# A change to a kernel

A Trainium2 kernel in raw Bass. Each change is traced through the code before it is run; then its result is given, and at the end why.

## The inputs

From the reference program:

~~~python
kernel_name = 'mk_audio_tower_d1_tok_aud1d768_r4_af593a'
~~~

The reference program's inputs, by name, type and shape:

~~~text
x: float32 [4, 120000]
L0_tok_cw0: float32 [128, 1, 10]
L0_tok_cb0: float32 [128]
L0_tok_gw0: float32 [128]
L0_tok_gb0: float32 [128]
L0_tok_cw1: float32 [128, 128, 3]
L0_tok_cb1: float32 [128]
L0_tok_gw1: float32 [128]
L0_tok_gb1: float32 [128]
L0_tok_cw2: float32 [128, 128, 3]
L0_tok_cb2: float32 [128]
L0_tok_gw2: float32 [128]
L0_tok_gb2: float32 [128]
L0_tok_cw3: float32 [128, 128, 3]
L0_tok_cb3: float32 [128]
L0_tok_gw3: float32 [128]
L0_tok_gb3: float32 [128]
L0_tok_cw4: float32 [128, 128, 3]
L0_tok_cb4: float32 [128]
L0_tok_gw4: float32 [128]
L0_tok_gb4: float32 [128]
L0_tok_cw5: float32 [128, 128, 2]
L0_tok_cb5: float32 [128]
L0_tok_gw5: float32 [128]
L0_tok_gb5: float32 [128]
L0_tok_pw: float32 [192, 128]
L0_tok_pb: float32 [192]
L0_attn_W_Q: float32 [12, 192, 64]
L0_attn_b_Q: float32 [12, 64]
L0_attn_W_K: float32 [12, 192, 64]
L0_attn_b_K: float32 [12, 64]
L0_attn_W_V: float32 [12, 192, 64]
L0_attn_b_V: float32 [12, 64]
L0_attn_W_O: float32 [12, 64, 192]
L0_attn_b_O: float32 [192]
L0_ffn_gate_w: float32 [192, 8]
L0_ffn_gate_b: float32 [8]
L0_ffn_w1: float32 [8, 192, 768]
L0_ffn_b1: float32 [8, 768]
L0_ffn_w2: float32 [8, 768, 192]
L0_ffn_b2: float32 [8, 192]
~~~

## The kernel

This version passes the check below. Parts that the changes do not touch are left out, as marked.

~~~python
from contextlib import ExitStack
import numpy as np
import concourse.bass as bass
from concourse import mybir
BATCH, SAMPLES = 4, 120000
COLS, PITCH = 125, 126
ROWS = [192, 96, 48, 24, 12, 6]
CONV_LAYERS, CH, GROUP = 6, 128, 4
TAPS0, STRIDE0 = 10, 5
PER_COL = SAMPLES // COLS
SUB, NBLK = 6, 32
WIN = STRIDE0 * (SUB - 1) + TAPS0
WSCALE = 64.0
BLK_STEP = SUB * STRIDE0
D, HEADS, DH, EXPERTS, FF = 192, 12, 64, 8, 768
# ... lines 16 to 19 left out
TT = -(-TOK // 128)
# ... lines 21 to 26 left out
SCALE = DH ** -0.5
MASKED = -1.0e5
ACT_ENGINE, DVE_ENGINE = "act", "dve"
def tile_rows(i):
    return LASTM if i == TT - 1 else 128
def tower_jobs():
    jobs = []
    t = 0
    for j in range(8):
        jobs += [("conv0", (j, i), (ACT_ENGINE,)) for i in range(3)]
        while t < ROWS[1] // 8 and min(16 * t + 16, ROWS[0] - 1) // 24 <= j - 1:
            jobs.append(("conv", (1, 8 * t, (4, 4)), (ACT_ENGINE,)))
            t += 1
    while t < ROWS[1] // 8 - 1:
        jobs.append(("conv", (1, 8 * t, (4, 4)), (ACT_ENGINE,)))
        t += 1
    jobs += [("conv", (1, r, (4,)), (ACT_ENGINE,)) for r in (ROWS[1] - 8, ROWS[1] - 4)]
    jobs.append(("group", (1,), (DVE_ENGINE,)))
    for layer in range(2, CONV_LAYERS):
        r = 0
        while r < ROWS[layer]:
            cut = (3, 3) if layer == 5 else (2, 2) if r == 0 else (4, 4) if ROWS[layer] - r > 8 else (4,)
            jobs.append(("conv", (layer, r, cut), (ACT_ENGINE,)))
            r += sum(cut)
# ... lines 51 to 60 stand in the diff
def pair_jobs(last):
    jobs = []
    for k in range(STEPS):
        ahead = k + 2
        if ahead < STEPS:
            jobs.append(("s", (ahead,), (ACT_ENGINE,)))
        elif ahead == STEPS + 1 and not last:
# ... lines 68 to 81 stand in the diff
    return [("xt", (0,), (DVE_ENGINE,)), ("xt", (1,), (DVE_ENGINE,)), ("gram", (), (DVE_ENGINE,)),
            ("taps", (), (DVE_ENGINE,)), ("chan", (), (DVE_ENGINE,)), ("group", (0,), (DVE_ENGINE,))]
def post_jobs():
    jobs = [("wo", (0,), (DVE_ENGINE,)), ("wo", (1,), (DVE_ENGINE,))]
    xt0, xt1, gram, taps, chan, group = samples_jobs()
    jobs += [xt0, xt1, gram, ("tr", (0,), (DVE_ENGINE,)), ("tr", (1,), (ACT_ENGINE,)), taps,
             chan, ("gate", (), (DVE_ENGINE,)), group]
    return jobs
def setup_jobs():
    jobs = [("cwt", (l,), (DVE_ENGINE,)) for l in range(1, CONV_LAYERS)]
    jobs += [("cw0t", (), (ACT_ENGINE,)), ("pwt", (), (ACT_ENGINE,))] + samples_jobs()
    return jobs + [("pad", (), (ACT_ENGINE,))] * (-len(jobs) % 4)
SETUP, TOWER, PAIR, LAST_PAIR, POST, MOE = range(6)
JOBS = {SETUP: setup_jobs(), TOWER: tower_jobs(), PAIR: pair_jobs(False), LAST_PAIR: pair_jobs(True),
        POST: post_jobs()}
def ring_length(phase):
    return sum(job[0] != "z" for job in JOBS[phase])
while (ring_length(TOWER) + ring_length(LAST_PAIR) + ring_length(POST)) % 4:
    JOBS[POST].append(("pad", (), (DVE_ENGINE,)))
assert ring_length(SETUP) % 4 == 0 and ring_length(PAIR) % 4 == 0
PHASES = (SETUP, TOWER, PAIR, LAST_PAIR, POST)
def ring_positions(phase):
    positions, r, of_pt = [], 0, {}
    for kind, args, _ in JOBS[phase]:
        if kind == "z":
            positions.append(of_pt[args])
            continue
        if kind == "pt":
            of_pt[args] = r
        positions.append(r)
        r += 1
    return positions
RING = {f: ring_positions(f) for f in PHASES}
# ... lines 115 to 119 left out
    return sum(engine in job[2] for job in JOBS[phase])
# ... lines 121 to 127 left out
COUNTS = {
    "ps_full": tuple(len(JOBS[f]) for f in PHASES),
    "act_freed": tuple(readers(f, ACT_ENGINE) for f in PHASES),
    "dve_freed": tuple(readers(f, DVE_ENGINE) for f in PHASES),
# ... lines 132 to 163 left out
def at(sem, phase, k, b=None, pr=None):
# ... lines 165 to 176 left out
def act_order(phase):
    order, held = [], None
    for n, (kind, args, who) in enumerate(JOBS[phase]):
        if ACT_ENGINE not in who:
            continue
        if kind == "s" and phase in (PAIR, LAST_PAIR):
            if held is not None:
                order.append(held)
            held = n
            continue
        order.append(n)
        if kind == "z" and held is not None:
            order.append(held)
# ... lines 190 to 193 left out
def freed(phase, engine, n):
    if engine == ACT_ENGINE and phase in (PAIR, LAST_PAIR):
        return ACT_ORDER[phase].index(n) + 1
    return sum(engine in job[2] for job in JOBS[phase][:n + 1])
def norm_chunk_of(layer, row):
    before = sum(len(NORM_CHUNKS[i]) for i in range(1, layer))
# ... lines 200 to 206 left out
def exp_done(phase, k):
    if k < 2 and phase != TOWER:
        return k - 1
    return freed(phase, ACT_ENGINE, job_index(phase, "s", (k,)))
def transposed_before(phase, k):
    if k < 0:
        return job_index(PAIR, "pt", (k + STEPS,)) + 1 - len(JOBS[PAIR])
    return job_index(phase, "pt", (k,)) + 1
def audio_tower(nc, ins, out):
    fp32, fp16, bf16, i32 = mybir.dt.float32, mybir.dt.float16, mybir.dt.bfloat16, mybir.dt.int32
# ... lines 217 to 221 left out
    with ctx:
# ... lines 223 to 227 left out
        ident_h = sb("ident_h", [128, 128], fp16)
# ... lines 229 to 231 left out
        cwt = [None] + [sb(f"cwt{l}", [CH, 2, 2 if l == 5 else 3, CH], fp16) for l in range(1, CONV_LAYERS)]
        cw0t = sb("cw0t", [3 * WIN, SUB, CH], fp16)
# ... lines 234 to 253 left out
        w0_parts = sb("w0_parts", [128, 2, 3, 128], fp16)
        w1_high = sb("w1_high", [128, 3, 128], fp16)
        w1_low = sb("w1_low", [128, 3, 128], fp16)
# ... lines 257 to 276 left out
        xstack = sb("xstack", [PITCH, NBLK, 3 * WIN], fp16)
        xt = sb("xt", [3 * WIN, NBLK, PITCH], fp16)
# ... lines 279 to 285 left out
        Y2, Y3, Y4, Y5 = Y1, H0 + 49 * PITCH, 30 * PITCH, H0 + 80 * PITCH
        ys = [None, rows_at(H0, 1), rows_at(Y2, 2), rows_at(Y3, 3), rows_at(Y4, 4), rows_at(Y5, 5)]
        hs = []
        for l, first in enumerate((0, 0, H0, 0, H0)):
            both = rows_at(first, l).bitcast(fp16)
            n = (ROWS[l] + 1) * PITCH
            hs.append((both[:, 0:n], both[:, n:2 * n]))
        cursor = [0]
        def take(n):
            a = arena[:, cursor[0]:cursor[0] + n]
            cursor[0] += n
            return a
        h5t = take(TOK)
        h = take(TT * D).rearrange("p (t d) -> p t d", d=D)
        xn = take(TT * D).rearrange("p (t d) -> p t d", d=D)
        xn_parts = take(TT * D).bitcast(fp16).rearrange("p (t a d) -> p t a d", t=TT, a=3)
        xt_parts = take(3 * TOK // 2).bitcast(fp16).rearrange("p (a t) -> p a t", a=3)
        xnt0 = take(TT * 128)
        xnt1 = take(TT * 128)
        zt = take(PAIRS * TT * 128).rearrange("p (a t) -> p a t", a=PAIRS)
        heads_first = cursor[0]
        q_full, k_full = take(TOK), take(TOK)
        q_parts = take(TOK).bitcast(fp16).rearrange("p (a t) -> p a t", a=2)
# ... lines 309 to 317 stand in the diff
        cwn = [None] + [take((2 if l == 5 else 3) * CH) for l in range(1, CONV_LAYERS)]
        cw0pad = take(SUB * 3 * WIN // 2).bitcast(fp16).rearrange("p (m k) -> p m k", m=SUB)
        pwn = take(2 * CH).rearrange("p (a c) -> p a c", a=2)
        cursor[0] = ARENA - EXPERTS * (FF + PAIRS * D + D)
        assert cursor[0] >= attention_end
        w1b = take(EXPERTS * FF).rearrange("p (e f) -> p e f", e=EXPERTS)
        w2 = take(EXPERTS * PAIRS * D).rearrange("p (e c d) -> p e c d", e=EXPERTS, c=FF // 128)
        b2 = take(EXPERTS * D).rearrange("p (e d) -> p e d", e=EXPERTS)
        cursor[0] = 0
        rows_of_tokens = take(TILES * ROW).rearrange("p (t r) -> p t r", r=ROW)
        before = take(128)
        ones = take(128)
        rank = take(TILES * EXPERTS).rearrange("p (t e) -> p t e", e=EXPERTS)
        per_tile = take(TILES * EXPERTS)
        running = take(TILES * EXPERTS)
        segment = take(TILES * EXPERTS)
        edges = take(TILES)
        counts = take(EXPERTS)
        ntiles = take(EXPERTS)
        tiles_end = take(EXPERTS)
        base = take(EXPERTS)
        slots_f = take(TILES)
# ... lines 340 to 349 left out
        for _ in range(2):
            xtile.append(take(D))
            rest.append(take(D + 1))
            xe0.append(take(128))
            xe1.append(take(128))
            hid.append(take(FF))
            hidt.append(take(FF).rearrange("p (c t) -> p c t", c=FF // 128))
            out_tile.append(take(D))
        assert cursor[0] <= ARENA - EXPERTS * (FF + PAIRS * D + D), cursor[0]
        ps = ctx.enter_context(nc.psum_tensor("ps", [128, 8 * 512], fp32))
        def slot(n):
            return ps[:, (n % 4) * 1024:(n % 4 + 1) * 1024]
        def bank(n, i):
            return ps[:, (n % 4) * 1024 + 512 * i:(n % 4) * 1024 + 512 * i + 512]
        S = {name: sem(name) for name in COUNTS}
# ... lines 365 to 387 left out
        def wait(eng, name, phase, k, b=None, pr=None):
            assert at(name, phase, k, 0, 0) > 0, (name, phase, k)
            eng.wait_ge(S[name], at(name, phase, k, b, pr))
# ... lines 391 to 403 left out
        def _(sp):
# ... lines 405 to 423 left out
            for n, name in enumerate("QKV"):
                for hh in range(2):
                    load(bqkv[DH * hh:DH * hh + DH, n, :],
                         ins[f"L0_attn_b_{name}"].rearrange("(a h) m -> h m a", h=2)[hh, :, :])
# ... lines 428 to 437 left out
            def stack_heads(phase, b, pr=None):
                wait(sp, "parts_ready", phase, 1, b, pr)
                for hh in range(2):
                    if hh == 1 and phase == PAIR:
                        wait(sp, "ps_full", phase, job_index(phase, "s", (STEPS - 1,)) + 1, b, pr)
                    rows = slice(DH * hh, DH * hh + DH)
                    for part in range(2):
                        half = slice(DH * part, DH * part + DH)
                        sp.dma_start(q_stack[half, hh, :], q_parts[rows, part, :]
                                     ).then_inc(S[f"head{hh}_stacked"], 16)
                        sp.dma_start(k_stack[half, hh, :, :], k_parts[rows, :, :]
                                     ).then_inc(S[f"head{hh}_stacked"], 16)
# ... lines 450 to 539 left out
        def _(pool):
# ... lines 541 to 564 left out
            const(g.memset(wscale_col[:, :], WSCALE))
# ... lines 566 to 572 left out
            def split_weights(phase, b=None, pr=None):
# ... lines 574 to 577 left out
                g.tensor_tensor(w0_parts[:, 0, :, :], wqkv0[:, :, :], times, ALU.mult)
                g.tensor_tensor(w1_high[:, :, :], wqkv1[:, :, :], times, ALU.mult)
                g.tensor_tensor(wqkv0[:, :, :], wqkv0[:, :, :], times, ALU.mult)
                g.tensor_tensor(wqkv1[:, :, :], wqkv1[:, :, :], times, ALU.mult).then_inc(S["w_step"], 1)
                wait(pool, "w_step", phase, 1, b, pr)
                g.tensor_tensor(w0_parts[:, 1, :, :], wqkv0[:, :, :], w0_parts[:, 0, :, :], ALU.subtract)
                g.tensor_tensor(w1_low[0:D1, :, :], wqkv1[0:D1, :, :], w1_high[0:D1, :, :], ALU.subtract
# ... lines 585 to 588 left out
            def split_next(b, pr):
                wait(pool, "head1_stacked", PAIR, 0, b, pr)
                once = ones_col[:, :].to_broadcast([128, TOK])
                for kind, full, parts in (("q", q_full, q_parts), ("k", k_full, k_parts)):
                    wait(pool, "act_freed", PAIR, freed(PAIR, ACT_ENGINE, job_index(PAIR, kind, ())), b, pr)
                    g.tensor_tensor(parts[:, 0, :], full, once, ALU.mult).then_inc(S[f"{kind}_high"], 1)
                    wait(pool, f"{kind}_high", PAIR, 1, b, pr)
                    last = g.tensor_tensor(parts[:, 1, :], full, parts[:, 0, :], ALU.subtract)
# ... lines 597 to 601 left out
            with pool.Fori(0, BATCH) as b:
                def low_parts(layer):
                    for unit in SPLITS:
                        if unit[0] == layer and low_engine(*unit) == "pool":
                            wait(pool, "hi_done", TOWER, SPLITS.index(unit) + 1, b)
                            src, high, low = split_views(*unit)
                            g.tensor_tensor(low, src, high, ALU.subtract).then_inc(S["lo_pool"], 1)
# ... lines 609 to 658 left out
            def scatter_out(i, par):
# ... lines 660 to 662 left out
                g.tensor_tensor(carry[:, par:par + 1], ones_col[:, :], ones_col[:, :], ALU.mult
# ... lines 664 to 674 left out
        def _(act):
# ... lines 676 to 680 left out
            for g, n, kind, args in jobs_of(SETUP):
                wait(act, "ps_full", SETUP, n + 1)
                if kind == "cw0t":
                    src = bank(g, 0).bitcast(fp16)[0:3 * WIN, 0:SUB * CH].rearrange("p (m c) -> p m c", m=SUB)
                    a.activation(cw0f[:, :], bank(g, 1)[0:TAPS0, 0:CH], ACT.Copy)
                    a.activation(cw0t[:, :, :], src, ACT.Copy).then_inc(S["act_freed"], 1)
                elif kind == "pwt":
                    a.activation(pwt[:, :], bank(g, 0)[:, 0:D], ACT.Copy).then_inc(S["act_freed"], 1)
                else:
                    a.activation(spare[:, n + 10:n + 11], bank(g, 0)[:, 0:1], ACT.Copy).then_inc(S["act_freed"], 1)
            def normalise(layer, b):
                wait(act, "affine_ready", TOWER, layer, b)
                r = 0
                for rows in NORM_CHUNKS[layer]:
# ... lines 695 to 699 left out
                    a.activation(dst, src, ACT.Gelu_apprx_tanh, bias=affine[:, 1:2], scale=affine[:, 0:1]
                                 ).then_inc(S["norm_done"], 1)
                    r += rows
            def attention_job(phase, g, n, kind, args, b, pr=None):
                if kind == "s":
                    (k,) = args
                    i, k_ = TILE_ORDER[k % TT], k % STEPS
                    m = tile_rows(i)
                    if phase != TOWER:
                        wait(act, "ps_full", phase, transposed_before(phase, k - PROBS), b, pr)
                    wait(act, "smax_done", phase, k + 1 if phase == TOWER else k - 1, b, pr)
                    a.activation(prob[k % PROBS][0:m, 0:128 * i + m], slot(g)[0:m, 0:128 * i + m], ACT.Exp,
                                 bias=nmax[0:m, k_:k_ + 1]).then_inc(S["act_freed"], 1)
                    return
                wait(act, "ps_full", phase, n + 1, b, pr)
                if kind in ("q", "k"):
                    if phase == PAIR:
                        wait(act, "parts_ready", phase, 0, b, pr)
                    dst, w = (q_parts, 0) if kind == "q" else (k_parts, 1)
                    src = slot(g).rearrange("p (k n) -> p k n", k=2)[:, :, 0:TOK // 2]
                    bias = bqkv[:, w, 0:1] if phase == TOWER else bqkv[:, w, bass.ds(pr + 1, 1)]
                    full = q_full if kind == "q" else k_full
                    unscale = (SCALE if kind == "q" else 1.0) / WSCALE
                    if phase == TOWER:
                        a.activation(dst[:, 0, :].rearrange("p (k n) -> p k n", k=2), src, ACT.Identity, bias=bias,
                                     scale=unscale)
                    a.activation(full.rearrange("p (k n) -> p k n", k=2), src, ACT.Identity, bias=bias,
# ... lines 727 to 745 stand in the diff
                    i, hh = TILE_ORDER[k % TT], k // TT
                    m = tile_rows(i)
                    wait(act, "dve_freed", phase, freed(phase, DVE_ENGINE, n), b, pr)
                    a.activation(z[0:m, i, DH * hh:DH * hh + DH], slot(g)[0:m, Z_AT:Z_AT + DH], ACT.Copy,
                                 scale=rinv[0:m, k:k + 1]).then_inc(S["act_freed"], 1)
            act.wait_ge(params_loaded, 16 * n_dmas[params_loaded])
            act.wait_ge(q_bias_scaled, 1)
            with act.Fori(0, BATCH) as b:
                layer = 0
                for g, n, kind, args in jobs_of(TOWER):
                    if kind == "conv":
                        if args[0] > 1 and args[1] == 0:
                            normalise(args[0] - 1, b)
                        layer, r, cut = args
                        wait(act, "ps_full", TOWER, n + 1, b)
                        rows = cut[0]
                        dst = ys[layer][:, r * PITCH:(r + sum(cut)) * PITCH]
                        src = slot(g).rearrange("p (k n) -> p k n", k=2)[:, 0:len(cut), 0:rows * PITCH]
                        a.activation(dst.rearrange("p (k n) -> p k n", k=len(cut)), src, ACT.Identity,
                                     scale=1.0 / WSCALE).then_inc(S["act_freed"], 1)
                    elif kind == "conv0":
                        j, i = args
# ... lines 768 to 779 left out
                        src = slot(g).rearrange("p (m n) -> p m n", m=2)[:, :, 0:4 * PITCH]
                        a.activation(stage[:, piece % STAGES, :].rearrange("p (m n) -> p m n", m=2), src,
                                     ACT.Gelu_apprx_tanh,
                                     bias=affine[:, 1:2], scale=affine[:, 0:1]).then_inc(S["act_freed"], 1)
                    elif kind in ("q", "k", "v", "s"):
                        attention_job(TOWER, g, n, kind, args, b)
                    else:
# ... lines 787 to 791 left out
                        a.activation(xt_parts[:, args[0], :], bank(g, 0).bitcast(fp16)[:, 0:TOK], ACT.Copy
                                     ).then_inc(S["act_freed"], 1)
# ... lines 794 to 798 left out
                for g, n, kind, args in jobs_of(POST):
                    wait(act, "ps_full", POST, n + 1, b)
                    a.activation(xnt1[0:D1, 0:TOK], slot(g)[0:D1, 0:TOK], ACT.Copy).then_inc(S["act_freed"], 1)
            def take_hidden(j, par):
                act.wait_ge(hid_full, j + 1)
                src = slot(1 + par).rearrange("p (k n) -> p k n", k=2)[:, :, 0:FF // 2]
                a.activation(hid[par].rearrange("p (k n) -> p k n", k=2), src, ACT.Gelu).then_inc(hid_taken, 1)
            def take_hidt_end(j, par):
                act.wait_ge(hidt_full, j + 1)
                a.activation(hidt[par][:, 4:6, :], bank(1 + par, 1)[:, 0:256].rearrange("p (c t) -> p c t", c=2),
                             ACT.Copy).then_inc(hidt_taken_act, 1)
# ... lines 810 to 817 left out
        def _(dve):
# ... lines 819 to 842 left out
            step(v.tensor_scalar(cw0s[:, :], cw0n[:, :], WSCALE, None, ALU.mult))
# ... lines 844 to 847 left out
            for m in range(SUB):
                o = STRIDE0 * m
                v.tensor_copy(cw0pad[:, m, WIN + o:WIN + o + TAPS0], cw0pad[:, m, o:o + TAPS0])
                last = v.tensor_tensor(cw0pad[:, m, 2 * WIN + o:2 * WIN + o + TAPS0], cw0s[:, :],
                                       cw0pad[:, m, o:o + TAPS0], ALU.subtract)
            last.then_inc(cw0_stacked, 1)
            for n, (kind, args, who) in enumerate(JOBS[SETUP]):
# ... lines 855 to 860 left out
                step(v.tensor_scalar(cwt[l][:, 0, :, :], src, WSCALE, None, ALU.mult))
                v.scalar_tensor_tensor(out=cwt[l][:, 1, :, :], in0=src, scalar=WSCALE, in1=cwt[l][:, 0, :, :],
                                       op0=ALU.mult, op1=ALU.subtract).then_inc(S["dve_freed"], 1)
            def group_stats(layer, pieces, b):
# ... lines 865 to 868 left out
                v.scalar_tensor_tensor(out=ms[:, 1:2], in0=ms[:, 0:1], scalar=ms[:, 0:1], in1=mv[:, 1:2],
                                       op0=ALU.mult, op1=ALU.add).then_inc(S["channel_stats"], 1)
            def group_affine(phase, layer, g, n, b=None):
                wait(dve, "ps_full", phase, n + 1, b)
                ins_ = v.tensor_copy(gm[:, :], bank(g, 0)[:, 0:2])
                ins_.then_inc(S["dve_freed"], 1)
                dve.wait_ge(S["dve_freed"], at("dve_freed", phase, freed(phase, DVE_ENGINE, n), b))
                step(v.scalar_tensor_tensor(out=tmp[:, 0:1], in0=gm[:, 0:1], scalar=gm[:, 0:1], in1=gm[:, 1:2],
                                            op0=ALU.mult, op1=ALU.subtract))
                v.tensor_scalar(tmp[:, 1:2], tmp[:, 0:1], -1.0, EPS, ALU.mult, ALU.add
                                ).then_inc(S["var_ready"], 1)
                step(v.tensor_tensor(tmp[:, 3:4], channel_par[:, 0, layer:layer + 1], gm[:, 0:1], ALU.subtract))
                wait(dve, "rstd_ready", phase, {SETUP: 1, TOWER: layer, POST: 2}[phase], b)
                scale = affine[:, 0:1] if layer else tmp[:, 0:1]
                step(v.tensor_tensor(scale, tmp[:, 2:3], channel_par[:, 1, layer:layer + 1], ALU.mult))
                if layer == 0:
                    v.tensor_scalar(affine[:, 0:1], scale, 1.0 / WSCALE, None, ALU.mult)
                v.scalar_tensor_tensor(out=affine[:, 1:2], in0=tmp[:, 3:4], scalar=scale,
                                       in1=channel_par[:, 2, layer:layer + 1], op0=ALU.mult, op1=ALU.add
# ... lines 888 to 893 left out
            def layernorm(meanwhile=None):
# ... lines 895 to 904 left out
                for i in range(TT):
                    m = tile_rows(i)
                    last = v.tensor_scalar(xn[0:m, i, :], h[0:m, i, :], lnmv[0:m, i, 0:1], lnr[0:m, i:i + 1],
                                           ALU.subtract, ALU.mult)
                if state["phase"] == TOWER:
# ... lines 910 to 913 left out
                    v.tensor_tensor(xn_parts[:, :, 1, :], xn[:, :, 0:128], xn_parts[:, :, 0, :], ALU.subtract)
                    last = v.tensor_tensor(xn_parts[:, :, 2, D1:128], xn[:, :, 128:D], xn_parts[:, :, 2, 0:D1],
                                           ALU.subtract)
                last.then_inc(S["xn_ready"], 1)
            def take_token_rows(g, part, in1, last_inc=True):
# ... lines 919 to 927 left out
                last.then_inc(S["dve_freed"], 1)
            def halo(layer, b):
                r = ROWS[layer] * PITCH
                high, low = hs[layer]
                v.tensor_copy(high[:, r:r + PITCH], high[:, 1:1 + PITCH])
                v.tensor_copy(low[:, r:r + PITCH], low[:, 1:1 + PITCH]).then_inc(S["halo_done"], 1)
            def split(unit, b):
                src, high, low = split_views(*unit)
                n = SPLITS.index(unit) + 1
                v.tensor_copy(high, src).then_inc(S["hi_done"], 1)
                if low_engine(*unit) == DVE_ENGINE:
                    dve.wait_ge(S["hi_done"], at("hi_done", TOWER, n, b))
                    v.tensor_tensor(low, src, high, ALU.subtract).then_inc(S["lo_dve"], 1)
            def wait_split(unit, b):
                wait(dve, "hi_done", TOWER, SPLITS.index(unit) + 1, b)
                for engine, name in ((DVE_ENGINE, "lo_dve"), ("pool", "lo_pool")):
                    if lows(engine, unit):
                        wait(dve, name, TOWER, lows(engine, unit), b)
            def attention_job(phase, n, kind, args, b, pr=None):
                g = slot_of(phase, n)
                wait(dve, "ps_full", phase, n + 1, b, pr)
                if kind in ("q", "k"):
                    wait(dve, "act_freed", phase, freed(phase, ACT_ENGINE, n), b, pr)
                    full, dst = (q_full, q_parts) if kind == "q" else (k_full, k_parts)
                    last = v.tensor_tensor(dst[:, 1, :], full, dst[:, 0, :], ALU.subtract)
                    if kind == "k":
                        last.then_inc(S["parts_ready"], 1)
                elif kind == "s":
                    (k,) = args
                    i, k_ = TILE_ORDER[k % TT], k % STEPS
                    m = tile_rows(i)
                    v.reduce_max(nmax[0:m, k_:k_ + 1], slot(g)[0:m, 0:128 * i + m], AX.X, negate=True
                                 ).then_inc(S["smax_done"], 1)
                elif kind == "pt":
                    (k,) = args
# ... lines 963 to 970 stand in the diff
                    v.reciprocal(rinv[0:m, k:k + 1], slot(g)[0:m, Z_AT + DH:Z_AT + DH + 1]
                                 ).then_inc(S["dve_freed"], 1)
                else:
                    assert kind == "zt"
                    a = PAIRS - 1 if pr is None else pr
                    dst = zt[:, a, 0:TOK] if pr is None else zt[:, bass.ds(a, 1), 0:TOK].rearrange("p a t -> p (a t)")
                    bias = bqkv[:, 2, a:a + 1] if pr is None else bqkv[:, 2, bass.ds(a, 1)]
                    v.tensor_scalar(dst, slot(g)[:, 0:TOK], bias, None, ALU.add).then_inc(S["dve_freed"], 1)
            last_bn = [None]
            def split_samples(phase, b=None):
                wait(dve, "x_loaded", phase, 32 if phase == SETUP else 0, b)
                main = xa[:, 0:PER_COL].rearrange("p (n k) -> p n k", k=BLK_STEP)
                tail = xa[:, BLK_STEP:BLK_STEP + PER_COL].rearrange("p (n k) -> p n k", k=BLK_STEP)[:, :, 0:WIN - BLK_STEP]
                v.tensor_copy(xstack[:, :, 0:BLK_STEP], main)
                step(v.tensor_copy(xstack[:, :, BLK_STEP:WIN], tail))
                v.tensor_tensor(xstack[:, :, WIN:WIN + BLK_STEP], main, xstack[:, :, 0:BLK_STEP], ALU.subtract)
                v.tensor_tensor(xstack[:, :, WIN + BLK_STEP:2 * WIN], tail, xstack[:, :, BLK_STEP:WIN], ALU.subtract)
                v.tensor_copy(xstack[:, :, 2 * WIN:3 * WIN], xstack[:, :, 0:WIN]).then_inc(S["x_split"], 1)
            def samples_job(phase, n, b=None):
                kind, args, _ = JOBS[phase][n]
                g = slot_of(phase, n)
                if kind == "xt":
# ... lines 993 to 995 left out
                    src = slot(g).bitcast(fp16)[0:3 * WIN, :].rearrange("p (k n) -> p k n", k=2)[:, :, 0:8 * PITCH]
                    dst = xt[:, half * i:half * i + half, :].rearrange("p (k n) c -> p k (n c)", k=2)
                    v.tensor_copy(dst, src).then_inc(S["dve_freed"], 1)
                elif kind in ("gram", "taps"):
# ... lines 1000 to 1002 left out
                    v.tensor_copy(dst[:, m:m + 1], bank(g, 1)[0:m, 0:1]).then_inc(S["dve_freed"], 1)
                elif kind == "chan":
# ... lines 1005 to 1007 left out
                    v.tensor_scalar(ms[:, 0:1], bank(g, 0)[:, TAPS0:TAPS0 + 1], 1.0 / count, bias, ALU.mult,
                                    ALU.add)
                    v.tensor_tensor(quad[:, :], bank(g, 0)[:, 0:TAPS0], cw0n[:, :], ALU.mult
                                    ).then_inc(S["dve_freed"], 1)
                    dve.wait_ge(S["dve_freed"], at("dve_freed", phase, freed(phase, DVE_ENGINE, n), b))
                    step(v.reduce_sum(mv[:, 0:1], quad[:, :], AX.X))
                    step(v.scalar_tensor_tensor(out=tmp[:, 0:1], in0=ms[:, 0:1], scalar=2.0, in1=bias,
                                                op0=ALU.mult, op1=ALU.subtract))
                    step(v.tensor_tensor(tmp[:, 1:2], tmp[:, 0:1], bias, ALU.mult))
                    v.scalar_tensor_tensor(out=ms[:, 1:2], in0=mv[:, 0:1], scalar=1.0 / count,
                                           in1=tmp[:, 1:2], op0=ALU.mult, op1=ALU.add
# ... lines 1019 to 1024 left out
            v.tensor_scalar(bqkv[:, 0, :], bqkv[:, 0, :], SCALE, None, ALU.mult).then_inc(q_bias_scaled, 1)
# ... lines 1026 to 1029 left out
            with dve.Fori(0, BATCH) as b:
                enter(TOWER, b)
                pieces = 0
                for n, (kind, args, who) in enumerate(JOBS[TOWER]):
                    g = n
                    if kind == "conv0":
                        wait(dve, "act_freed", TOWER, freed(TOWER, ACT_ENGINE, n), b)
                        split((0, 3 * args[0] + args[1]), b)
                    elif kind == "group":
# ... lines 1039 to 1051 left out
                    elif kind == "conv":
# ... lines 1053 to 1055 left out
                            halo(0, b)
                        wait(dve, "act_freed", TOWER, freed(TOWER, ACT_ENGINE, n), b)
                        rows = ys[layer].rearrange("p (r c) -> p r c", c=PITCH)
                        for c in cut:
                            if r + c == ROWS[layer]:
                                v.bn_stats(bn[:, pieces, :], rows[:, r:r + c - 1, 0:COLS])
                                last_bn[0] = v.bn_stats(bn[:, pieces + 1, :], rows[:, r + c - 1, 0:COLS - 1])
                                pieces += 2
                            else:
                                last_bn[0] = v.bn_stats(bn[:, pieces, :], rows[:, r:r + c, 0:COLS])
                                pieces += 1
                            r += c
                    elif kind == "embed":
                        wait(dve, "ps_full", TOWER, n + 1, b)
                        take_token_rows(g, args[0], lambda i, k, m: pb_b[0:m, :] if k == 1 else
                                        pb_b[:, :].unsqueeze(1).to_broadcast([128, 2, D]))
                        dve.wait_ge(S["dve_freed"], at("dve_freed", TOWER, freed(TOWER, DVE_ENGINE, n), b))
                        if args[0] == 0:
                            token_stats(range(4))
                        else:
                            layernorm()
                    elif kind == "xtr" and DVE_ENGINE in who:
# ... lines 1078 to 1086 stand in the diff
                    enter(PAIR, b, pr)
                    for n, (kind, args, who) in enumerate(JOBS[PAIR]):
                        if DVE_ENGINE in who or kind == "s":
                            attention_job(PAIR, n, kind, args, b, pr)
                    leave()
                enter(LAST_PAIR, b)
                for n, (kind, args, who) in enumerate(JOBS[LAST_PAIR]):
                    if DVE_ENGINE in who or kind == "s":
                        attention_job(LAST_PAIR, n, kind, args, b)
                leave()
                enter(POST, b)
                split_samples(POST, b)
                for i in range(TT):
                    m = tile_rows(i)
                    last = v.tensor_tensor(h[0:m, i, :], h[0:m, i, :], bo_b[0:m, :], ALU.add)
                step(last)
                for n, (kind, args, who) in enumerate(JOBS[POST]):
                    g = slot_of(POST, n)
                    if DVE_ENGINE not in who or (kind, args) == ("xt", (0,)):
                        continue
                    if kind in ("xt", "gram", "taps", "chan", "group"):
                        samples_job(POST, n, b)
                        continue
                    wait(dve, "ps_full", POST, n + 1, b)
                    if kind == "wo":
                        take_token_rows(g, args[0], lambda i, k, m: h[0:m, i, :] if k == 1 else h[:, i:i + 2, :])
                        dve.wait_ge(S["dve_freed"], at("dve_freed", POST, freed(POST, DVE_ENGINE, n), b))
# ... lines 1114 to 1119 left out
                    elif kind == "tr":
                        v.tensor_copy(xnt0[:, 0:TOK], slot(g)[:, 0:TOK]).then_inc(S["dve_freed"], 1)
                    elif kind == "gate":
# ... lines 1123 to 1125 left out
                        v.tensor_tensor(logits[0:LASTM, TT - 1, :], src[0:LASTM, TT - 1, :], gate_b[0:LASTM, :],
                                        ALU.add).then_inc(S["dve_freed"], 1)
                        dve.wait_ge(S["dve_freed"], at("dve_freed", POST, freed(POST, DVE_ENGINE, n), b))
# ... lines 1129 to 1131 left out
                        step(v.tensor_tensor(pick[:, :, :], pick[:, :, :],
                                             prefer[:, :].unsqueeze(1).to_broadcast([128, TT, EXPERTS]), ALU.mult))
# ... lines 1134 to 1139 left out
                    else:
                        v.tensor_copy(spare[:, 4 + n:5 + n], bank(g, 0)[:, 0:1]).then_inc(S["dve_freed"], 1)
# ... lines 1142 to 1152 left out
            chain(v.tensor_tensor_scan(running, segment, per_tile, 0.0, ALU.mult, ALU.add))
# ... lines 1154 to 1159 left out
            chain(v.tensor_tensor_scan(tiles_end, ones[:, 0:EXPERTS], ntiles, 0.0, ALU.mult, ALU.add))
            chain(v.tensor_tensor(base, tiles_end, ntiles, ALU.subtract))
            chain(v.tensor_scalar(base, base, 128.0, None, ALU.mult))
            chain(v.tensor_tensor(running, running, per_tile, ALU.subtract))
            chain(v.tensor_tensor(rank, rank, run_et.rearrange("p e t -> p t e"), ALU.add))
            chain(v.tensor_tensor(rank, rank, base.unsqueeze(1).to_broadcast([128, TILES, EXPERTS]), ALU.add))
            chain(v.tensor_tensor(rank, rank, onehot[:, :, :], ALU.mult))
# ... lines 1167 to 1207 left out
        def _(pe):
            t = nc.tensor
            def slot_free(phase, n, b=None, pr=None):
                if phase in (PAIR, LAST_PAIR):
# ... lines 1212 to 1214 left out
                    jobs = [m for m, position in enumerate(RING[of]) if position == r]
                    for engine, name in ((ACT_ENGINE, "act_freed"), (DVE_ENGINE, "dve_freed")):
                        read = [m for m in jobs if engine in JOBS[of][m][2]]
                        if read:
                            count = freed(of, engine, read[-1])
# ... lines 1220 to 1223 left out
                if phase != SETUP and n == 0:
                    wait(pe, "act_freed", phase, 0, b, pr)
                    wait(pe, "dve_freed", phase, 0, b, pr)
                if n >= 4:
                    for engine, name in ((ACT_ENGINE, "act_freed"), (DVE_ENGINE, "dve_freed")):
                        if engine in JOBS[phase][n - 4][2]:
                            wait(pe, name, phase, freed(phase, engine, n - 4), b, pr)
            def carry_wait(g):
                t.transpose(bank(g, 0)[:, 384:512], ident[:, :], ident[:, :])
            def samples_job(phase, n, b=None):
                kind, args, _ = JOBS[phase][n]
# ... lines 1235 to 1238 left out
                if kind == "xt":
# ... lines 1240 to 1242 left out
                    for i in range(half):
                        dst = bank(g, i // 8).bitcast(fp16)[0:3 * WIN, (i % 8) * PITCH:(i % 8 + 1) * PITCH]
                        last = t.transpose(dst, xstack[:, half * args[0] + i, :], ident_h[0:PITCH, 0:PITCH])
                elif kind == "gram":
# ... lines 1247 to 1251 left out
                elif kind == "taps":
                    wait(pe, "dve_freed", phase, freed(phase, DVE_ENGINE, before(n)), b)
# ... lines 1254 to 1267 left out
                elif kind == "chan":
                    wait(pe, "dve_freed", phase, freed(phase, DVE_ENGINE, before(n)), b)
# ... lines 1270 to 1277 left out
            for n, (kind, args, who) in enumerate(JOBS[SETUP]):
                slot_free(SETUP, n)
                if kind in ("xt", "gram", "taps", "chan", "group"):
                    if kind == "chan":
                        wait(pe, "act_freed", SETUP, freed(SETUP, ACT_ENGINE, job_index(SETUP, "cw0t", ())))
# ... lines 1283 to 1290 left out
                elif kind == "cw0t":
                    pe.wait_ge(cw0_stacked, 1)
                    dst = bank(n, 0).bitcast(fp16)
# ... lines 1294 to 1296 left out
                elif kind == "pwt":
# ... lines 1298 to 1302 left out
            def token_transposes(g, part):
                for i in range(TT):
                    m = tile_rows(i)
                    if part == 0:
                        last = t.transpose(slot(g)[:, 128 * i:128 * i + m], xn[0:m, i, 0:128], ident[0:m, 0:m])
                    else:
                        last = t.transpose(slot(g)[0:D1, 128 * i:128 * i + m], xn[0:m, i, 128:D], ident[0:m, 0:m])
# ... lines 1310 to 1315 left out
            def attention_job(phase, n, kind, args, b, pr=None):
# ... lines 1317 to 1319 left out
                if kind in ("q", "k"):
                    if kind == "q":
                        wait(pe, "w_split", phase, 0, b, pr)
                    if kind == "q" and phase == TOWER:
                        wait(pe, "dve_freed", TOWER, freed(TOWER, DVE_ENGINE, n - 1), b)
                        wait(pe, "act_freed", TOWER, freed(TOWER, ACT_ENGINE, n - 1), b)
# ... lines 1326 to 1332 left out
                elif kind == "v":
                    for i in range(TT):
                        m = tile_rows(i)
                        terms = projection_terms(2, slice(128 * i, 128 * i + m))
                        for k, (weights, x) in enumerate(terms):
                            last = t.matmul(slot(g)[0:m, 128 * i:128 * i + 128], x, weights, start=k == 0,
                                            stop=k == len(terms) - 1)
                elif kind == "s":
                    (k,) = args
                    i, hh = TILE_ORDER[k % TT], k % STEPS // TT
                    m = tile_rows(i)
                    if phase == TOWER:
# ... lines 1345 to 1347 left out
                        terms = [(q_parts[0:DH, a, q_cols], k_parts[0:DH, c, :]) for a, c in ((0, 0), (0, 1), (1, 0))]
                    else:
# ... lines 1350 to 1353 left out
                        q = q_stack[:, hh, 128 * i:128 * i + m]
                        terms = [(q, k_stack[:, hh, a, :]) for a in range(2)]
                    end = 128 * i + m
                    for lo in range(0, end, 512):
                        hi = min(lo + 512, end)
                        diagonal = lo <= 128 * i < hi
                        for a, (q, keys) in enumerate(terms):
                            last = t.matmul(slot(g)[0:m, lo:hi], q, keys[:, lo:hi], start=a == 0,
                                            stop=a == len(terms) - 1 and not diagonal)
                        if diagonal:
                            last = t.matmul(slot(g)[0:m, 128 * i:end], ident_b[0:m, 0:m], causal_b[0:m, 0:m],
                                            start=False, stop=True)
                elif kind == "pt":
                    (k,) = args
                    i = TILE_ORDER[k % TT]
                    m = tile_rows(i)
                    wait(pe, "act_freed", phase, exp_done(phase, k), b, pr)
                    for c in range(i + 1):
                        kk = tile_rows(c)
                        last = t.transpose(slot(g)[0:kk, 128 * c:128 * c + m],
                                           prob[k % PROBS][0:m, 128 * c:128 * c + kk], ident[0:m, 0:m])
                elif kind == "z":
                    (k,) = args
                    i, hh = TILE_ORDER[k % TT], k // TT
                    m = tile_rows(i)
# ... lines 1379 to 1391 stand in the diff
                    wait(pe, "act_freed", phase, freed(phase, ACT_ENGINE, done), b, pr)
                    for i in range(TT):
                        m = tile_rows(i)
                        last = t.transpose(slot(g)[:, 128 * i:128 * i + m], z[0:m, i, :], ident[0:m, 0:m])
                last.then_inc(S["ps_full"], 1)
            pe.wait_ge(params_loaded, 16 * n_dmas[params_loaded])
            with pe.Fori(0, BATCH) as b:
                for n, (kind, args, who) in enumerate(JOBS[TOWER]):
                    g = n
                    if kind in ("q", "k", "v", "s"):
                        attention_job(TOWER, n, kind, args, b)
                        continue
                    slot_free(TOWER, n, b)
                    if kind == "conv0":
                        j, i = args
                        for k in range(2):
                            last = t.matmul(bank(g, k)[:, 0:4 * PITCH], cw0t[:, 2 * i + k, :],
                                            xt[:, 4 * j:4 * j + 4, :].rearrange("p k c -> p (k c)"),
                                            start=True, stop=True)
                    elif kind == "group":
                        wait(pe, "channel_stats", TOWER, args[0], b)
                        last = t.matmul(bank(g, 0)[:, 0:2], group_avg[:, :], ms[:, :], start=True, stop=True)
                    elif kind == "conv":
# ... lines 1415 to 1435 left out
                    elif kind == "embed":
# ... lines 1437 to 1443 left out
                    else:
# ... lines 1445 to 1447 left out
                        for i in range(TT):
                            m = tile_rows(i)
                            last = t.transpose(bank(g, 0).bitcast(fp16)[:, 128 * i:128 * i + m],
# ... lines 1451 to 1457 left out
                for n, (kind, args, who) in enumerate(JOBS[POST]):
# ... lines 1459 to 1474 left out
                    elif kind == "tr":
# ... lines 1476 to 1478 left out
                    elif kind == "gate":
                        wait(pe, "dve_freed", POST, freed(POST, DVE_ENGINE, job_index(POST, "tr", (0,))), b)
                        wait(pe, "act_freed", POST, freed(POST, ACT_ENGINE, job_index(POST, "tr", (1,))), b)
# ... lines 1482 to 1490 left out
            wait(pe, "act_freed", MOE, 0)
            wait(pe, "dve_freed", MOE, 0)
# ... lines 1493 to 1514 left out
            def make_hidt(j, par):
                pe.wait_ge(hid_taken, j + 1)
                for c in range(FF // 128):
                    last = t.transpose(slot(1 + par)[:, 128 * c:128 * c + 128], hid[par][:, 128 * c:128 * c + 128],
# ... lines 1519 to 1559 left out
_INS = (["x"] + [f"L0_tok_{p}{l}" for l in range(CONV_LAYERS) for p in ("cw", "cb", "gw", "gb")]
        + ["L0_tok_pw", "L0_tok_pb"] + [f"L0_attn_{p}_{q}" for q in "QKVO" for p in ("W", "b")]
# ... lines 1562 to 1575 left out
~~~

## The check

Each version is built for the chip and then run in the instruction-level simulator with its race detector on. The run must end, and the outputs must be finite and agree with the reference within bounds. A version can fail by a data race, a semaphore race, a deadlock, NaN or inf, wrong values, a read of memory that it has not written, or a refusal by the build. The simulator fills memory that was never written with NaN and refuses most reads of bytes that still belong to an earlier tile.

## Change 1, to the kernel above

~~~diff
--- before.py
+++ after.py
@@ -51,10 +51,11 @@
         jobs.append(("group", (layer,), (DVE_ENGINE,)))
     jobs += [("embed", (0,), (DVE_ENGINE,)), ("embed", (1,), (DVE_ENGINE,))]
     jobs += [("xtr", (0,), (DVE_ENGINE,)), ("xtr", (1,), (ACT_ENGINE,)), ("xtr", (2,), (DVE_ENGINE,))]
-    jobs += [("q", (), (ACT_ENGINE,)), ("k", (), (ACT_ENGINE,)), ("v", (), (ACT_ENGINE,))]
+    jobs += [("q", (), (ACT_ENGINE,)), ("k", (), (ACT_ENGINE,)), ("v", (), (DVE_ENGINE, ACT_ENGINE))]
     jobs += [("s", (k,), (ACT_ENGINE,)) for k in range(2)]
     return jobs
 PROBS = 3
+PSCALE = 256.0
 Z_AT = TT * 128
 TILE_ORDER = (0, 4, 1, 5, 2, 3)
 STEPS = 2 * TT
@@ -68,14 +69,14 @@
             jobs.append(("s", (STEPS,), (ACT_ENGINE,)))
         if k in (TT - 1, TT) and not last:
             jobs.append(("q" if k == TT - 1 else "k", (), (ACT_ENGINE,)))
-        jobs.append(("pt", (k,), (DVE_ENGINE, ACT_ENGINE) if TILE_ORDER[k % TT] >= 4 else (DVE_ENGINE,)))
+        jobs.append(("pt", (k,), (DVE_ENGINE, ACT_ENGINE)))
         if k:
             jobs.append(("z", (k - 1,), (DVE_ENGINE, ACT_ENGINE)))
     if not last:
         jobs.append(("s", (STEPS + 1,), (ACT_ENGINE,)))
     jobs.append(("z", (STEPS - 1,), (DVE_ENGINE, ACT_ENGINE)))
     if not last:
-        jobs.append(("v", (), (ACT_ENGINE,)))
+        jobs.append(("v", (), (DVE_ENGINE, ACT_ENGINE)))
     jobs.append(("zt", (), (DVE_ENGINE,)))
     return jobs
 def samples_jobs():
@@ -309,9 +310,10 @@
         k_parts = take(TOK).bitcast(fp16).rearrange("p (a t) -> p a t", a=2)
         q_stack = take(TOK).bitcast(fp16).rearrange("p (h t) -> p h t", h=2)
         k_stack = take(2 * TOK).bitcast(fp16).rearrange("p (h a t) -> p h a t", h=2, a=2)
-        vt = take(TT * 2 * (DH + 1)).rearrange("p (t h c) -> p t h c", h=2, c=DH + 1)
+        vt_high = take(TT * (DH + 2)).bitcast(fp16).rearrange("p (t h c) -> p t h c", h=2, c=DH + 2)
+        vt_low = take(TT * DH).bitcast(fp16).rearrange("p (t h c) -> p t h c", h=2, c=DH)
         prob = [take(TT * 128) for _ in range(PROBS)]
-        probt = [take(TT * 128).rearrange("p (t c) -> p t c", c=128) for _ in range(2)]
+        probt = [take(TT * 128).bitcast(fp16).rearrange("p (a t c) -> p a t c", a=2, c=128) for _ in range(2)]
         z = take(TT * 128).rearrange("p (t c) -> p t c", c=128)
         attention_end = cursor[0]
         cursor[0] = 0
@@ -727,19 +729,15 @@
                                  scale=unscale).then_inc(S["act_freed"], 1)
                 elif kind == "v":
                     src = slot(g)[:, 0:TT * 128].rearrange("p (t h c) -> p t h c", h=2, c=DH)
-                    a.activation(vt[:, :, :, 0:DH], src, ACT.Copy, scale=1.0 / WSCALE
+                    a.activation(vt_high[:, :, :, 0:DH], src, ACT.Copy, scale=1.0 / WSCALE
                                  ).then_inc(S["act_freed"], 1)
                 elif kind == "pt":
                     (k,) = args
                     i = TILE_ORDER[k % TT]
                     m = tile_rows(i)
                     src = slot(g).rearrange("p (t c) -> p t c", c=128)
-                    if i == 4:
-                        a.activation(probt[k % 2][:, 4, 0:m], src[:, 4, 0:m], ACT.Copy
-                                     ).then_inc(S["act_freed"], 1)
-                    else:
-                        a.activation(probt[k % 2][:, 4:6, 0:m], src[:, 4:6, 0:m], ACT.Copy
-                                     ).then_inc(S["act_freed"], 1)
+                    a.activation(probt[k % 2][:, 0, 0:i + 1, 0:m], src[:, 0:i + 1, 0:m], ACT.Copy, scale=PSCALE
+                                 ).then_inc(S["act_freed"], 1)
                 else:
                     assert kind == "z"
                     (k,) = args
@@ -963,8 +961,16 @@
                     i = TILE_ORDER[k % TT]
                     m = tile_rows(i)
                     src = slot(g).rearrange("p (t c) -> p t c", c=128)
-                    w = min(i + 1, 4)
-                    v.tensor_copy(probt[k % 2][:, 0:w, 0:m], src[:, 0:w, 0:m]).then_inc(S["dve_freed"], 1)
+                    high, low = (probt[k % 2][:, a, 0:i + 1, 0:m] for a in range(2))
+                    wait(dve, "act_freed", phase, freed(phase, ACT_ENGINE, n), b, pr)
+                    v.scalar_tensor_tensor(out=low, in0=src[:, 0:i + 1, 0:m], scalar=PSCALE, in1=high,
+                                           op0=ALU.mult, op1=ALU.subtract).then_inc(S["dve_freed"], 1)
+                elif kind == "v":
+                    src = slot(g)[:, 0:TT * 128].rearrange("p (t h c) -> p t h c", h=2, c=DH)
+                    wait(dve, "act_freed", phase, freed(phase, ACT_ENGINE, n), b, pr)
+                    v.scalar_tensor_tensor(out=vt_low[:, :, :, :], in0=src, scalar=1.0 / WSCALE,
+                                           in1=vt_high[:, :, :, 0:DH], op0=ALU.mult, op1=ALU.subtract
+                                           ).then_inc(S["dve_freed"], 1)
                 elif kind == "z":
                     (k,) = args
                     m = tile_rows(TILE_ORDER[k % TT])
@@ -1078,9 +1084,9 @@
                         wait(dve, "ps_full", TOWER, n + 1, b)
                         v.tensor_copy(xt_parts[:, args[0], :], bank(g, 0).bitcast(fp16)[:, 0:TOK]
                                       ).then_inc(S["dve_freed"], 1)
-                    elif kind in ("q", "k", "s"):
+                    elif kind in ("q", "k", "v", "s"):
                         if kind == "q":
-                            v.memset(vt[:, :, :, DH:DH + 1], 1.0)
+                            v.memset(vt_high[:, :, :, DH:DH + 1], 1.0)
                         attention_job(TOWER, n, kind, args, b)
                 leave()
                 with dve.Fori(0, PAIRS - 1) as pr:
@@ -1379,13 +1385,16 @@
                     if k == 0:
                         wait(pe, "act_freed", phase, 0, b, pr)
                     done = job_index(phase, "pt", (k,))
+                    wait(pe, "act_freed", phase, freed(phase, ACT_ENGINE, done), b, pr)
                     wait(pe, "dve_freed", phase, freed(phase, DVE_ENGINE, done), b, pr)
-                    if i >= 4:
-                        wait(pe, "act_freed", phase, freed(phase, ACT_ENGINE, done), b, pr)
                     for c in range(i + 1):
                         kk = tile_rows(c)
-                        last = t.matmul(slot(g)[0:m, Z_AT:Z_AT + DH + 1], probt[k % 2][0:kk, c, 0:m],
-                                        vt[0:kk, c, hh, :], start=c == 0, stop=c == i)
+                        p_high, p_low = (probt[k % 2][0:kk, a, c, 0:m] for a in range(2))
+                        v_high, v_low = vt_high[0:kk, c, hh, 0:DH + 1], vt_low[0:kk, c, hh, :]
+                        z_and_sum = slot(g)[0:m, Z_AT:Z_AT + DH + 1]
+                        t.matmul(z_and_sum, p_high, v_high, start=c == 0, stop=False)
+                        t.matmul(slot(g)[0:m, Z_AT:Z_AT + DH], p_high, v_low, start=False, stop=False)
+                        last = t.matmul(z_and_sum, p_low, v_high, start=False, stop=c == i)
                 else:
                     assert kind == "zt"
                     done = job_index(phase, "z", (STEPS - 1,))
~~~

### Trace

1. Inventory, in the diff's order.
 - Job lists: `v` (TOWER, PAIR) and every `pt` now name both engines; `PSCALE = 256.0` is new.
 - Arena: `vt` becomes fp16 `vt_high` (pitch 66) and `vt_low` (pitch 64); `probt` becomes fp16 with a part axis.
 - ACT: `v` writes `vt_high`; `pt` copies all `i + 1` blocks, times 256, into part 0. It increments `act_freed`.
 - DVE: `pt` and `v` wait for ACT and write the low parts. They increment `dve_freed`.
 - DVE, TOWER: `v` is admitted to `attention_job`; the memset of ones goes to column 64 of `vt_high`.
 - PE: `z` waits for both engines always and issues three matmuls per block at columns 768 to 832.

2. Sizes. `TT * 128 = 768 = Z_AT` within a 1024-column slot fits TT = 6, and `TILE_ORDER` has six entries. The old `vt` took 6·2·65 = 780 words. The new pair takes 6·66 = 396 plus 6·64 = 384, which is 780 words again. As fp16, 396 words are 792 = 6·2·66 elements and 384 words are 768 = 6·2·64. `probt` keeps 768 words, or 1536 fp16 = 2·6·128. `attention_end` does not move, so space and later addresses are unchanged. Element 65 of each `vt_high` row is never written; the slice `0:DH + 1` ends at 64 and never reads it.

3. Counts. Do constants disagree with the extra readers? `COUNTS` uses `len(JOBS[f])` and `readers(f, ...)`; both follow the job tuples. `freed` for DVE counts tuples, and for ACT in pairs uses `ACT_ORDER[phase].index(n) + 1`. Each new reader increments once: ACT `v` and `pt` have `act_freed`, DVE `v` and `pt` have `dve_freed`. `ring_length` counts jobs rather than readers, so the modulus assertions hold. `slot_free` tests `engine in JOBS[of][m][2]`, so it sees the new readers among the pair jobs.

4. ACT order in PAIR. First trips: s2 is held, pt0 is appended; s3 arrives, so s2 is appended and s3 held; then pt1, z0, s3. The middle is pt(k), z(k-1), s(k+2). The end is pt11, z10, s12, z11, s13, v. Lines 190 to 193 are left out, but the deferral is not edited, and `v` was already an ACT job. Thus `exp_done(0) = -1` and `exp_done(1) = 0`, relative to the phase end, still cover s12 and s13.

5. Can the DVE wait on ACT make a cycle? For trip k, PE runs s(k+2), pt(k), z(k-1); DVE runs max of s(k+2), pt(k), z(k-1); ACT runs pt(k), z(k-1), s(k+2). ACT pt(k) needs only `ps_full`. PE pt(k) needs the exp of s(k), which ACT finished in trip k-2. DVE pt(k) then needs ACT pt(k), already runnable. PE z(k-1) needs both readers of pt(k-1). ACT z(k-1) needs DVE's reciprocal, whose predecessor DVE pt(k) needs only ACT pt(k), earlier on ACT. At k = 5 the ring is s7, q, pt5, then s8 reuses pt4's slot after z4. At k = 6 the job `k` reuses s7's slot, and ACT s7 follows z4. The last trip needs z11 before s13 on ACT; PE issues s13, then z11. Z11 needs pt11's readers, neither of which needs s13's exp. No cycle closes.

6. `probt` reuse. Take k = 2 on buffer 0. ACT writes part 0 only after `wait(act, "ps_full", phase, n + 1, b, pr)` for pt2. PE places z0 before pt2, so z0's matmuls are complete. Is DVE's read of part 0 at pt0 also over? z0 itself waited for `dve_freed` of pt0, so the chain DVE, PE, ACT orders it. DVE writes part 1 after the same `ps_full` wait and reads part 0 after `wait(dve, "act_freed", ...)`. PE waits for both counts before z. Closed, including pt0 of the next pair, which follows z10 in the PE stream.

7. `vt` reuse. PAIR's `v` comes after z11 in PE order, so its `ps_full` value certifies that the reads of the old `vt_high` and `vt_low` ended. For the next z0, `if k == 0: wait(pe, "act_freed", phase, 0, b, pr)` covers `vt_high`. Who covers `vt_low`? DVE's `v` increment precedes pt0's increment on the same counter, so the z0 wait on `dve_freed` includes it. In TOWER the tuple `("q", "k", "v", "s")` admits the DVE call; otherwise the count would be short. The ones memset is earlier on the strict-FIFO DVE queue and precedes those later increments.

8. PSUM. ACT and DVE read the same banks for pt and v. The Trainium skill's PSUM page says two engines on one bank and quadrant collide even when both read. DVE waits for ACT's completion increment, so they are serial. The z matmul writes bank 1 of pt's slot, formerly guarded by ACT only for i of 4 or more; now both waits are unconditional.

9. Accumulation. At c = 0 the first matmul has `start=True` over 65 columns, clearing the bank's bits and setting those 65. The high-times-low matmul names 64 of them, so it adds; the third adds over 65. At c = i it closes with `stop`. For i = 0 the sequence is start, add, stop. For i = 5 it is eighteen matmuls with one start. The Trainium skill's PSUM page gives exactly this add on set bits. No other group opens in that bank meanwhile: pt's data has already been taken.

10. Arithmetic. `prob` is exp minus the maximum, at most 1, so the high part is at most 256 and fits fp16. The ones column sums p_high + p_low, which is 256 times the row sum, so `rinv` removes PSCALE. `vt_low` is raw/64 minus high, matching the high scale. Only low times low is dropped, about 2^-22 relative. Values hold.

11. Operands. Both sides of each z matmul are fp16. `scalar_tensor_tensor` has one PSUM input and one SBUF input, which the PSUM page allows, and writes SBUF. Its `v` form has three free dimensions (6, 2, 64), but the PSUM source and `vt_low` are contiguous and `vt_high` steps evenly by 66. Whether the builder wants them folded is not printed; nothing visible refuses it.

12. Stale rows. For i = 5 the copy reads all 128 partitions, though the transpose writes only `0:kk` of block 5. The old copies covered the same blocks 0 to 5, so these are not newly read bytes. New is times 256 into fp16: a leftover above about 256 would become inf there. Matmuls take `[0:kk, ...]`, so such a value cannot reach z. An inspection of every intermediate could object; the size of those leftovers cannot be formed.

13. Weighing. No certain fault was found. The riskiest access is DVE's read of `probt` part 0 and its later overwrite by ACT; `wait(dve, "act_freed", phase, freed(phase, ACT_ENGINE, n), b, pr)` closes the read, and z's `dve_freed` wait closes the overwrite. Small residues are inf in unused rows and the three-dimensional operand. The forecast is a pass.

Verdict before the run: it passes the check (chance of passing: 86 in 100).

### Result

The version passed the check. It also gave the right result on a Trainium2 chip.

## Why change 1 passed

A near version failed with a data race:

~~~text
PsumBankConflict: PSUM bank conflict (core 0): PE WRITE(ps) and the earlier DVE READ(ps) both use PSUM bank 1, partitions 0-31, and nothing orders them: the earlier instruction is DVE instruction #312 and engine PE is only synchronized with DVE instructions through #310.
[cut]
~~~

From that version to this one:

~~~diff
--- before.py
+++ after.py
@@ -1387,4 +1387,5 @@
                     done = job_index(phase, "pt", (k,))
                     wait(pe, "act_freed", phase, freed(phase, ACT_ENGINE, done), b, pr)
+                    wait(pe, "dve_freed", phase, freed(phase, DVE_ENGINE, done), b, pr)
                     for c in range(i + 1):
                         kk = tile_rows(c)
@@ -1394,6 +1395,4 @@
                         t.matmul(z_and_sum, p_high, v_high, start=c == 0, stop=False)
                         t.matmul(slot(g)[0:m, Z_AT:Z_AT + DH], p_high, v_low, start=False, stop=False)
-                        if c == 0:
-                            wait(pe, "dve_freed", phase, freed(phase, DVE_ENGINE, done), b, pr)
                         last = t.matmul(z_and_sum, p_low, v_high, start=False, stop=c == i)
                 else:
~~~

The easiest place to break is PE's first write of a `z` job. `z` shares the slot of its `pt`: the transposed probabilities lie within columns 0 to 767, and `z_and_sum = slot(g)[0:m, Z_AT:Z_AT + DH + 1]` starts at column 768, inside the slot's second bank. For the tiles with i of 4 or 5, the DVE's `scalar_tensor_tensor` for the low part now reads blocks from column 512 on, which lie in that same bank. Before the change only ACT read those blocks; DVE stopped at `w = min(i + 1, 4)`.

`wait(pe, "dve_freed", phase, freed(phase, DVE_ENGINE, done), b, pr)`, placed before the block loop, therefore orders two things: the SBUF low part before `p_low` is used, and DVE's PSUM read before PE writes the bank.

The near version kept the same wait but placed it after the first two matmuls of block 0, enough for `p_low` only. Its message reports a PE write and an earlier DVE read of bank 1, partitions 0-31, with nothing ordering them. The DVE instruction is likely the low-part read of a `pt` with i of 4 or more. The rule comes from the message and the PSUM skill page: two engines must be ordered by bank and quadrant, even at different columns.

The trace in hindsight. The forecast was right. Step 8 decided it: it names the `z` write into the second bank of the slot of `pt` and the now unconditional waits, though it says little of DVE as a new reader there. Step 5 and step 6 closed the cycle and reuse doubts soundly.

Step 7 is sound too: DVE's `v` increment does precede pt0's on the same counter, and the printed tuple `("q", "k", "v", "s")` admits the DVE call in TOWER.

The result settles the three-dimensional operand of step 11 and the worry about intermediates in step 12. Step 4 leaned on `act_order` with lines 190 to 193 left out.

To carry over. When a second engine starts reading a PSUM slot that a later matmul also writes, check that the wait on that reader stands before the first write into the bank, and not only before the first use of what the reader produced.
